# A change to a kernel

A Trainium2 kernel in raw Bass. Each change is traced through the code before it is run; then its result is given, and at the end why.

## The inputs

From the reference program:

~~~python
kernel_name = 'mk_gnn_resnorm_d2_gnn_r8_f34a00'
~~~

The reference program's inputs, by name, type and shape:

~~~text
x: float32 [3125, 1024]
src: int32 [50000]
dst: int32 [50000]
L0_gnn_W: float32 [1024, 1024]
L0_gnn_att_src: float32 [4, 256]
L0_gnn_att_dst: float32 [4, 256]
L0_gnn_bias: float32 [1024]
L1_gnn_rms_w: float32 [1024]
L1_gnn_W_down: float32 [1024, 256]
L1_gnn_Wl: float32 [256, 256]
L1_gnn_Wr: float32 [256, 256]
L1_gnn_att: float32 [4, 64]
L1_gnn_W_up: float32 [256, 1024]
~~~

## The kernel

This version passes the check below. Parts that the changes do not touch are left out, as marked.

~~~python
import concourse.bass as bass
from concourse import mybir
from contextlib import ExitStack
F32 = mybir.dt.float32
I32 = mybir.dt.int32
BF16 = mybir.dt.bfloat16
ALU = mybir.AluOpType
ACT = mybir.ActivationFunctionType
AX = mybir.AxisListType
P = 128
N, E, D, H, C = 3125, 50000, 1024, 4, 256
HID = 256
# ... lines 13 to 15 left out
NT = -(-N // P)
# ... lines 17 to 20 left out
NC = -(-E // P)
# ... lines 22 to 24 left out
U = 4
LOWT = BF16
WN = 64
NW = -(-N // WN)
NWP = 2 * NT
T = -(-(NC + NW - 1) // (2 * U)) * 2 * U
MISS = 4096.0
TB = T // NB
NG = T // U
NGC = -(-NC // U)
RINGC = 64
GU = 5
NU = NG // GU
# ... lines 38 to 46 left out
PARTS = 3
W9 = 2 * H + 1
# ... lines 49 to 51 left out
def wait(eng, sem, value):
    if not isinstance(value, int) or value > 0:
        eng.wait_ge(sem, value)
class Chain:
    def __init__(self, eng, sem, per=0, base=0):
        self.eng, self.sem, self.per, self.base, self.k = eng, sem, per, base, 0
# ... lines 58 to 64 left out
def pipelined(eng, n, stages, ahead=4, ring=2, unroll=1, stops=()):
    last = n + max(lag for lag, _ in stages)
    first = ahead + -ahead % ring
    body = ring * unroll
    count = max(0, (n - first) // body)
    def turns(v0, v1):
        for v in range(v0, min(v1, last)):
            for lag, f in stages:
                t = v - lag
                if 0 <= t < n:
                    f(t, t % ring, t // ring)
    turns(0, first)
    at, end = first, first + count * body
    for stop, act in [*stops, (end, None)]:
        assert at <= stop <= end and (stop - first) % body == 0
        if stop > at:
            with eng.Fori(0, (stop - at) // body) as i:
                for par in range(body):
                    for lag, f in stages:
                        c = at + par - lag
                        f(body * i + c, c % ring, unroll * i + c // ring)
        at = stop
        if act:
            act()
    turns(end, last)
def bc(ap, shape):
    return ap.to_broadcast(shape)
class StepTiles:
    def __init__(self, eng, dtab, name, steps=U, tiles=NT):
        self.eng, self.dtab, self.steps, self.tiles = eng, dtab, steps, tiles
        self.regs = [eng.alloc_register(f"{name}_d{j}") for j in range(steps)]
    def load(self, g):
        self.eng.reg_load(self.regs, self.dtab[0:1, bass.ds(g * self.steps, self.steps)])
        return [self.eng.snap(r, min_val=0, max_val=self.tiles - 1) for r in self.regs]
# ... lines 99 to 102 left out
    def wait(self, sem, value):
        if isinstance(value, int) and value <= 0:
            return
        self.pool.wait_ge(sem, value)
        self.pool.reg_alu(self.bound, self.bound, self.rows - 1, ALU.min)
    def rows_of(self, out, table, idx):
        return self.pool.indirect_dma_start(out, None, table, bass.IndirectOffsetOnAxis(ap=idx, axis=0),
                                            bounds_check=self.bound, oob_is_err=False)
# ... lines 111 to 115 left out
def order_edges(nc, sem, psum, dst, src, dst_t, src_t, bound, load_weights, arena,
                constants):
    assert KEY_BLOCKS * KEYS == E and ROW * 125 == E
    with ExitStack() as ph:
        def sb(name, shape, dt=F32):
            return ph.enter_context(nc.sbuf_tensor("order_" + name, shape, dt))
# ... lines 122 to 241 left out
def gnn_kernel(nc, x, src, dst, w0, att_s, att_d, bias, rms_w, w_down, wl, wr, att1, w_up, out):
# ... lines 243 to 247 left out
    xp_t = nc.dram_tensor("xp_table", ((NT - 1) * P + WN, D), F32, kind="Internal").ap()
    x1_t = nc.dram_tensor("x1_table", (NP, D), F32, kind="Internal").ap()
    xe_t = nc.dram_tensor("edge_rows", (NG, P, U * XLW), F32, kind="Internal").ap()
    xl_t = nc.dram_tensor("xl_table", (NP, XLW), F32, kind="Internal").ap()
    top = ExitStack()
    def sem(name):
        return top.enter_context(nc.semaphore(name))
# ... lines 255 to 258 left out
    with top:
        def keep(name, shape, dt=F32):
            return top.enter_context(nc.sbuf_tensor(name, shape, dt))
        ident = keep("ident", [P, P])
        iotar = keep("iotar", [P, P])
        pidx = keep("pidx", [P, 1])
        ldst = keep("ldst", [P, T])
        wdst = keep("wdst", [P, T])
        isrc = keep("isrc", [P, T], I32)
        csrc = keep("csrc", [P, T], I32)
        isfirst = keep("isfirst", [P, T])
        tabs = keep("tabs", [P, T], I32)
        dtab, wtab, ctab, tick = tabs[0:1, :], tabs[32:33, :], tabs[64:65, :], tabs[96:97, :]
        rs_f = keep("rs_f", [TB, NB, P], LOWT)
        rs_b = keep("rs_b", [TB, NB, P], LOWT)
        pen = keep("pen", [TB, NB, P], LOWT)
        lead = [keep(f"lead_{d}", [TB, NB, P], LOWT) for d in "fb"]
        any_f = keep("any_f", [H, T])
        any_b = keep("any_b", [H, T])
        w9 = keep("w9", [P, T, W9])
        acc = keep("acc", [P, NT, D])
# ... lines 280 to 289 stand in the diff
        s_xp = sem("p1_xp")
        FIRST_K = 4
        with ExitStack() as ph:
            def sb(name, shape, dt=F32):
                return ph.enter_context(nc.sbuf_tensor(name, shape, dt))
            w9f = w9[:].rearrange("p t n -> p (t n)")
            atts, attd = w9f[:, 0:D], w9f[:, D:2 * D]
            NJ = 4
            junk = w9f[:, 2 * D:2 * D + NJ * C].rearrange("p (j n) -> p j n", j=NJ)
            NPAIR = -(-NT // 2)
            GROUPS, COLS = 4, 32
            QUADS = [range(q, min(q + GROUPS, NPAIR)) for q in range(0, NPAIR, GROUPS)]
            aT = w9f[:, 0:len(QUADS) * 2 * P].rearrange("p (q n) -> p q n", q=len(QUADS))
            W_FIRST = 3
            HALF = 4 * GROUPS
            assert 5 * KEYS + EC <= (NT - 1) * D
# ... lines 306 to 319 left out
            lasti, lastf, lastw = isrc[0:1, 0:NC], wdst[0:1, 0:NC], isfirst[0:1, 0:NC]
            iotc = any_f[0:1, 0:NC]
            ones = any_b[0:1, 0:P]
            iotf = zacc[0:1].rearrange("p t n -> p (t n)")[:, 0:T]
            ioti, ioty, less = tabs[:, 0:NC], csrc[0:1, :], ldst[0:TB, 0:NC]
            wa = nt0[:].rearrange("p t i n -> p (t i n)")[:, 0:2 * KD * COLS].bitcast(F32)\
# ... lines 326 to 329 left out
            assert NPAIR * 2 * P >= 2 * D + NJ * C
# ... lines 331 to 380 left out
            def load_x(sp, pairs):
                for p in pairs:
                    if p == NPAIR - 1:
                        sp.dma_start(acc[0:N_LAST, 2 * p, :], x[p * 2 * P:N, :]).then_inc(s_xi[p], 16)
# ... lines 385 to 388 left out
            def constants(pool):
# ... lines 390 to 392 left out
                nc.gpsimd.memset(acc[:, NT - 1, :], 0.0).then_inc(s_pad, 1)
                nc.gpsimd.memset(ident[:], 0.0).then_inc(s_ident, 1)
# ... lines 395 to 397 left out
                nc.gpsimd.iota(ioti, pattern=[[WN, NC]], base=0, channel_multiplier=0).then_inc(s_iota, 1)
                pool.wait_ge(s_iota, 1)
                nc.gpsimd.tensor_copy(iotc, ioti[0:1, :]).then_inc(s_iota, 1)
                nc.gpsimd.iota(stepi[:], pattern=[[WN * TB, NB]], base=0, channel_multiplier=WN).then_inc(s_iota, 1)
# ... lines 402 to 405 left out
                nc.gpsimd.tensor_copy(iotar[:], ioti[:, 0:P]).then_inc(s_iota, 1)
# ... lines 407 to 413 left out
            order_edges(nc, sem, psum, dst, src, dst_t, src_t, bound, load_weights, acc[:].rearrange("p t n -> p (t n)"),
# ... lines 415 to 440 left out
            with nc.Block() as block:
# ... lines 442 to 486 left out
                def _(act):
                    def evict(t):
                        act.wait_ge(s_tr, t + 1)
                        r = t % 2
                        nc.scalar.activation(acc[:, t, :], psum[:, 2 * r:2 * r + 2].rearrange("p b n -> p (b n)"),
                                             ACT.Copy).then_inc(s_xT, 1)
                    def take_a(q):
                        act.wait_ge(s_am, q + 1)
                        n = min(2 * P, (NT - 2 * GROUPS * q) * P)
                        nc.scalar.activation(aT[:, q, 0:n], psum[:, 4 + 2 * (q % 2), 0:n], ACT.Copy).then_inc(s_ac, 1)
# ... lines 497 to 507 left out
                    nc.scalar.activation(ldst[:], psum[:, 4, 0:T], ACT.Copy).then_inc(s_tq, 1)
                    nc.scalar.activation(wdst[:], psum[:, 7, 0:T], ACT.Copy).then_inc(s_tq, 1)
# ... lines 510 to 513 left out
                def _(pe):
# ... lines 515 to 526 left out
                    def products_a(q):
                        if q == 0:
                            pe.wait_ge(s_wa, 1)
                        tiles = min(2 * QUADS[q][-1] + 2, NT)
                        pe.wait_ge(s_xT, tiles)
# ... lines 532 to 545 left out
                    def sums(i):
# ... lines 547 to 576 left out
                def _(dve):
# ... lines 578 to 620 left out
                    link(nc.vector.scalar_tensor_tensor(out=dneg[:], in0=ci[:], scalar=float(WN), in1=step128[:],
                                                        op0=ALU.mult, op1=ALU.subtract))
                    link(nc.vector.tensor_scalar(di[:], dneg[:], -1.0 / WN, None, ALU.mult))
                    link(nc.vector.tensor_scalar_min(dcl[:], di[:], float(NW - 1)))
# ... lines 625 to 632 left out
                    link(nc.vector.scalar_tensor_tensor(out=toff[:], in0=toff[:], scalar=float(WN), in1=dneg[:],
                                                        op0=ALU.mult, op1=ALU.add))
                    dve.wait_ge(s_cs, 1)
                    nc.vector.tensor_copy(chi[:].rearrange("p q j -> p (q j)"), psum[:, 5, 0:NGC * U])
# ... lines 637 to 645 left out
                    link(nc.vector.scalar_tensor_tensor(out=val, in0=wrow, scalar=float(WN), in1=val,
# ... lines 647 to 660 left out
                    nc.vector.tensor_copy(af[:], bc(lead_f[:, :, P - 1:P], [TB, NB, H]))
                    nc.vector.tensor_copy(ab[:], bc(val[:, :, 0:1], [TB, NB, H])).then_inc(s_lw, 1)
# ... lines 663 to 670 left out
                    link(nc.vector.tensor_copy(nt0[:, :, 0, :], nodes))
                    link(nc.vector.tensor_copy(as0[:, :, 0, :], a_sum))
                    for i in range(1, PARTS):
                        link(nc.vector.tensor_tensor(nodes, nodes, nt0[:, :, i - 1, :], ALU.subtract))
                        link(nc.vector.tensor_tensor(a_sum, a_sum, as0[:, :, i - 1, :], ALU.subtract))
                        link(nc.vector.tensor_copy(nt0[:, :, i, :], nodes))
                        link(nc.vector.tensor_copy(as0[:, :, i, :], a_sum))
                    dve.wait_ge(s_tp, 1)
                    nc.vector.tensor_copy(isrc[:], psum[:, 5, 0:T]).then_inc(s_tq, 1)
                    nc.vector.tensor_copy(isfirst[:], psum[:, 6, 0:T]).then_inc(s_tq, 1)
                    dve.wait_ge(s_tp, 2)
                    nc.vector.tensor_copy(wtab, psum[0:1, 7, 0:T])
                    nc.vector.scalar_tensor_tensor(out=ctab, in0=psum[0:1, 7, 0:T], scalar=-1.0, in1=iotf,
                                                   op0=ALU.mult, op1=ALU.add)
# ... lines 685 to 691 stand in the diff
        rows = w_sb[:].rearrange("p (g j) n -> p g j n", g=2)
        with ExitStack() as ph:
            def sb(name, shape, dt=F32):
                return ph.enter_context(nc.sbuf_tensor(name, shape, dt))
            xp_st = sb("xp_st", [P, 2, D])
            bias_bc = sb("bias_bc", [P, D])
            lt = sb("lt_bc", [P, GU, U, P], BF16)
            onehot_t = sb("onehot_t", [P, 2, U, P], BF16)
            at_dst = sb("at_dst", [P, GU, U, 2 * H])
            esum = sb("esum", [P, 2, U, H])
            low_bc = sb("low_bc", [P, GU, U, P], BF16)
            onehot_low = sb("onehot_low", [P, 2, U, P], BF16)
            onehot_hi = sb("onehot_hi", [P, 2, U, NT])
# ... lines 705 to 708 left out
            v, sv, fw, bw = (acc[0:TB, KEPT + 2 * i:KEPT + 2 * i + 2, :].rearrange("p t (b h e) -> p (t b) h e", b=2, h=H)
                             for i in range(4))
            assert NB == 4 and KEPT + 8 < NU and GU * NU == NG
            s_bias = sem("p1_bias")
            s_xe = sem("p1_xe")
            s_xs = [sem(f"p1_xs{i}") for i in range(2)]
# ... lines 715 to 730 left out
            def pairs(eng, unit):
# ... lines 732 to 736 left out
                for u in range(2 * (PICK_UNITS // 2), NU):
                    unit(u, u % 2, u)
            with nc.Block() as block:
                @block.sync
                def _(sp):
                    sp.dma_start(bias_bc[:], bias.partition_broadcast(P)).then_inc(s_bias, 16)
                    def store_xp(u, s, m):
                        sp.wait_ge(s_xe, u + 1)
                        sp.dma_start(xp_t[bass.ds(u * P, P), :], xp_st[:, s, :]).then_inc(s_xs[s], 16)
                    pipelined(sp, NT - 1, [(0, store_xp)], 2, 2)
                    sp.wait_ge(s_xe, NT)
                    for i in range(2):
                        sp.dma_start(xp_t[(NT - 1) * P:(NT - 1) * P + WN, i * 512:(i + 1) * 512],
                                     xp_st[WN * i:WN * (i + 1), 0, 0:512]).then_inc(s_last_xp, 16)
                @block.scalar
                def _(act):
# ... lines 753 to 771 left out
                    act.wait_ge(s_xp, NU)
# ... lines 773 to 782 left out
                    def take_weights(b):
                        act.wait_ge(scan["t4"], b + 1)
                        nc.scalar.activation(w9[:, b * TB:(b + 1) * TB, 0:H].rearrange("p t h -> p h t"),
                                             psum[:, 4 + 2 * (b % 2), 0:H * TB].rearrange("p (h t) -> p h t", h=H),
                                             ACT.Copy).then_inc(s_wv, 1)
# ... lines 788 to 797 left out
                def _(pe):
                    tiles = StepTiles(pe, dtab, "p1")
# ... lines 800 to 848 left out
                    pe.wait_ge(s_lg, NG)
# ... lines 850 to 895 left out
                def _(dve):
# ... lines 897 to 901 left out
                    def onehots(g, i, s, m):
                        dve.wait_ge(s_lt[i], loaded(i, m))
                        wait(dve, s_pg, g - 1)
                        nc.vector.tensor_scalar(onehot_t[:, s].rearrange("p j e -> p (j e)"),
                                                lt[:, i].rearrange("p j e -> p (j e)"), pidx[:], None,
                                                ALU.is_equal).then_inc(s_ot, 1)
# ... lines 908 to 911 left out
                    def logits(g, i, s):
                        cs = chunks.load(g)
                        dve.wait_ge(s_at, g + 1)
                        dve.wait_ge(s_hd, min(g + 1, NGC) if isinstance(g, int) else g + 1)
# ... lines 916 to 923 left out
                    def compare_sources(q, i, s, m):
                        dve.wait_ge(s_lt[i], loaded(i, m))
                        wait(dve, s_hp, q - 1)
                        nc.vector.tensor_scalar(onehot_low[:, s].rearrange("p j e -> p (j e)"),
                                                low_bc[:, i].rearrange("p j e -> p (j e)"), pidx[:], None,
                                                ALU.is_equal).then_inc(s_hl, 1)
                        nc.vector.tensor_tensor(
                            onehot_hi[:, s], bc(iotar[:, 0:NT].unsqueeze(1), [P, U, NT]),
                            bc(chi[:, bass.ds(q, 1), :].rearrange("p a j -> p (a j)").unsqueeze(2), [P, U, NT]),
                            ALU.is_equal).then_inc(s_hh, 1)
                    def pick_sources(q, s):
# ... lines 935 to 937 left out
                        nc.vector.tensor_tensor(
                            picked[:], psum[:, 6 + s, 0:U * NT * H].rearrange("p (j t h) -> p j t h", j=U, t=NT),
                            bc(onehot_hi[:, s].unsqueeze(3), [P, U, NT, H]), ALU.mult).then_inc(s_hm, 1)
# ... lines 941 to 944 left out
                    def evict_xp(u, r, m):
# ... lines 946 to 948 left out
                        wait(dve, s_xs[r], 16 * m)
# ... lines 950 to 986 left out
                    for b in range(NB):
                        dve.wait_ge(scan["t1"], b + 1)
                        nc.vector.tensor_tensor(v[:, b], psum[0:TB, 4 + b, :].rearrange("p (h e) -> p h e", h=H),
                                                bc(pen[:, b, :].unsqueeze(1), [TB, H, P]), ALU.add).then_inc(s_vd, 1)
# ... lines 991 to 1023 left out
                    def first_weights(b):
                        dve.wait_ge(scan["t4"], b + 1)
                        nc.vector.tensor_tensor(w9[:, b * TB:(b + 1) * TB, H:2 * H].rearrange("p t h -> p h t"),
                                                psum[:, 5 + 2 * (b % 2), 0:H * TB].rearrange("p (h t) -> p h t", h=H),
                                                bc(isfirst[:, b * TB:(b + 1) * TB].unsqueeze(1), [P, H, TB]), ALU.mult)\
# ... lines 1029 to 1037 left out
                            shift(b - 2, back[b - 2])
                    evict_xp(23, 1, 11)
                    first_weights(0)
                    dve.wait_ge(scan["m"], NB)
                    for b in range(1, NB):
                        first_weights(b)
                        if b < NB - 1:
                            nc.vector.memset(acc[:, KEPT + 2 + 2 * b:KEPT + 4 + 2 * b, :], 0.0)
                    dve.wait_ge(s_xp, NT)
                    dve.wait_ge(s_xs[0], 16 * 12)
                    for i in range(2):
                        half = slice(WN * i, WN * (i + 1))
                        last = nc.vector.tensor_tensor(xp_st[half, 0, 0:512], psum[half, 0, :],
# ... lines 1051 to 1072 stand in the diff
                    gather.wait(s_last_xp, 32)
                    for i in range(T):
                        g, j = i // U, i % U
                        if i == 2 * U:
                            gather.wait(s_clr, 1)
                        gather.wait(s_mm, i - 3 * U + 1)
# ... lines 1079 to 1143 stand in the diff
        SUMS = NWP * 2 * HS
        SUMS0 = 4 * NB * H * P
        acc1, acc1_odd = (accf[:, SUMS0 + i * SUMS:SUMS0 + (i + 1) * SUMS].rearrange("p (w h n) -> p w h n", w=NWP, h=2) for i in range(2))
        with ExitStack() as ph:
            def sb(name, shape, dt=F32):
                return ph.enter_context(nc.sbuf_tensor(name, shape, dt))
            zn = sb("zn", [P, NT, W9])
            wd = sb("wd", [P, KD, HID])
            rmsw = sb("rmsw", [P, KD])
            wlr = sb("wlr", [P, KH, 2 * XLW])
            att_bc = sb("att_bc", [P, HID])
            noself = sb("noself", [P, NT])
            wself = sb("wself", [P, NT, H])
# ... lines 1157 to 1161 left out
            g0 = w9[:].rearrange("p t n -> p (t n)")[:, 0:3 * D].rearrange("p (s n) -> p s n", s=3)
# ... lines 1163 to 1177 left out
            both = sb("both", [P, H])
            att_lin = w9[:].rearrange("p t n -> p (t n)")[:, 3 * D:3 * D + HID]
# ... lines 1180 to 1188 left out
            def slots(s, m):
                return s % 2, 3 * m + s // 2, s % 3, 2 * m + s // 3
            with nc.Block() as block:
                @block.gpsimd
                def _(pool):
# ... lines 1194 to 1197 left out
                    def store_x1(t, s, m):
                        s2, m2, s3, m3 = slots(s, m)
                        order.wait(S["x1"], t + 1)
                        pool.dma_start(x1_t[bass.ds(t * P, P), :], y[:, s3, :]).then_inc(s_x1s[s3], 16)
                    def store_xl(t, s, m):
                        s2, m2, s3, m3 = slots(s, m)
                        order.wait(S["sf"], t + 1)
                        pool.dma_start(xl_t[bass.ds(t * P, P), :], xls[:, s2, 0:XLW]).then_inc(s_xls[s2], 16)
                    pipelined(pool, NT, [(3, store_x1), (6, store_xl)], AHEAD, 6)
                @block.sync
                def _(sp):
                    def load_sums(t, s, m):
                        s2, m2, s3, m3 = slots(s, m)
# ... lines 1211 to 1216 left out
                    def load(t, s, m):
                        s2, m2, s3, m3 = slots(s, m)
                        wait(sp, S["mv"], t - 2)
                        if isinstance(t, int) and t == 0:
                            sp.wait_ge(S["clr"], 1)
                        rows, xp_rows = (N_LAST, WN) if isinstance(t, int) and t == NT - 1 else (P, P)
                        sp.dma_start(xpt[0:xp_rows, s3, :], xp_t[bass.ds(t * P, xp_rows), :]).then_inc(s_ld[s3], 16)
                        for r0, r1 in LAST_PARTS if rows == N_LAST else ((0, P),):
                            sp.dma_start(xin[r0:r1, s3, :], x[bass.ds(t * P + r0, r1 - r0), :]).then_inc(s_ld[s3], 16)
# ... lines 1226 to 1242 left out
                def _(act):
                    act.wait_ge(S["z"], 1)
                    act.wait_ge(S["clr"], 3)
                    def divide(t, s, m):
                        s2, m2, s3, m3 = slots(s, m)
                        act.wait_ge(s_g[s3], 64 * m3 + 64)
# ... lines 1249 to 1253 left out
                    def deviation(t, s, m):
                        s2, m2, s3, m3 = slots(s, m)
                        act.wait_ge(S["mv"], t + 1)
                        nc.scalar.activation(sd[:, s2:s2 + 1], mv[:, s2, 1:2], ACT.Sqrt, bias=eps[:, 0:1])                          .then_inc(S["sd"], 1)
                    def normalise(t, s, m):
                        s2, m2, s3, m3 = slots(s, m)
# ... lines 1260 to 1264 left out
                    def take_xT(t, s, m):
                        s2, m2, s3, m3 = slots(s, m)
                        act.wait_ge(S["tr"], t + 1)
                        wait(act, S["hp"], t - 1)
                        nc.scalar.activation(xT[:, s2].rearrange("p k n -> p (k n)"),
                                             psum[:, 2 * s2:2 * s2 + 2].rearrange("p a b -> p (a b)"),
                                             ACT.Copy).then_inc(S["xT"], 1)
                    def take_hT(t, s, m):
                        s2, m2, s3, m3 = slots(s, m)
                        act.wait_ge(S["ht"], t + 1)
                        wait(act, S["lr"], t - 1)
                        nc.scalar.activation(hT[:, s2].rearrange("p k n -> p (k n)"), psum[:, 5, 0:HID],
                                             ACT.Copy).then_inc(S["hT"], 1)
                    def take_xlr(t, s, m):
                        s2, m2, s3, m3 = slots(s, m)
# ... lines 1280 to 1282 left out
                        nc.scalar.activation(xls[:, s2, :], psum[:, 6, 0:XLW], ACT.Copy).then_inc(S["xlr"], 1)
                        nc.scalar.activation(xr[:, bass.ds(t, 1), 0:XLW].rearrange("p a n -> p (a n)"),
                                             psum[:, 7, 0:XLW], ACT.Copy).then_inc(S["xlr"], 1)
# ... lines 1286 to 1288 left out
                def _(pe):
# ... lines 1290 to 1295 left out
                    def transposes(t, s, m):
                        s2, m2, s3, m3 = slots(s, m)
# ... lines 1298 to 1303 left out
                    def down(t, s, m):
                        s2, m2, s3, m3 = slots(s, m)
# ... lines 1306 to 1311 left out
                    def transposes_h(t, s, m):
                        s2, m2, s3, m3 = slots(s, m)
# ... lines 1314 to 1318 left out
                    def left_right(t, s, m):
                        s2, m2, s3, m3 = slots(s, m)
# ... lines 1321 to 1332 left out
                def _(dve):
                    sums = Chain(dve, sem("n_zc"))
                    dve.wait_ge(S["zt"], 1)
                    sums(nc.vector.tensor_copy(zn[:].rearrange("p t n -> p (t n)"), psum[:, 0, 0:NT * W9]))
                    divisor(nc, sums, zn[:], noself, wself, rz, sw, 0.0).then_inc(S["z"], 1)
# ... lines 1338 to 1359 left out
                    def combine(t, s, m):
                        s2, m2, s3, m3 = slots(s, m)
                        linkB.tile(t)
                        wait(dve, S["tr"], t - 2)
                        wait(dve, s_x1s[s3], 16 * m3)
                        dve.wait_ge(S["y0"], t + 1)
                        dve.wait_ge(s_ld[s3], 32 * m3 + (48 if isinstance(t, int) and t == NT - 1 else 32))
# ... lines 1367 to 1380 left out
                    def factors(t, s, m):
                        s2, m2, s3, m3 = slots(s, m)
# ... lines 1383 to 1388 left out
                    def rms(t, s, m):
                        s2, m2, s3, m3 = slots(s, m)
                        dve.wait_ge(S["sr"], t + 1)
                        nc.vector.reciprocal(rr[:, s2:s2 + 1], sr[:, s2:s2 + 1]).then_inc(S["rr"], 1)
                    def scale_h(t, s, m):
                        s2, m2, s3, m3 = slots(s, m)
# ... lines 1395 to 1399 left out
                    def self_logit(t, s, m):
                        s2, m2, s3, m3 = slots(s, m)
# ... lines 1402 to 1420 left out
        with ExitStack() as ph:
            def sb(name, shape, dt=F32):
                return ph.enter_context(nc.sbuf_tensor(name, shape, dt))
# ... lines 1424 to 1435 left out
            s_r = [sem(f"q_r{i}") for i in range(2)]
# ... lines 1437 to 1446 left out
            with nc.Block() as block:
                @block.gpsimd
                def _(pool):
                    gather = PoolGather(pool, N, bound)
                    for g in range(NGC + 2):
                        if g >= 2:
                            gather.wait(s_r[g % 2], 64 * (g // 2))
                            gather.wait(s_fetched, g - 2)
                            nc.gpsimd.memset(tick[:, g - 2:g - 1], 0).then_inc(s_fetched, 1)
                        if g < NGC:
# ... lines 1457 to 1460 left out
                            for c in range(g * U, (g + 1) * U):
                                gather.rows_of(rows[:, c % RINGC, :], xl_t, csrc[:, c:c + 1]).then_inc(s_r[g % 2], 16)
                @block.sync
                def _(sp):
# ... lines 1465 to 1468 left out
                    def store_rows(g, s, m):
# ... lines 1470 to 1475 left out
                        sp.wait_ge(s_fetched, sp.snap(group_of, min_val=0, max_val=NGC - 1) + 1)
# ... lines 1477 to 1481 left out
                    for i in range(4):
                        sp.wait_ge(s_xe[i], 64 * (-(-(NG - i) // 4)))
                @block.scalar
                def _(act):
                    act.dma_start(att_bc[:], att1.rearrange("h c -> (h c)").partition_broadcast(P)).then_inc(s_att, 16)
                    def load(g, s, m):
                        wait(act, s_ot, g - (LTR - 1))
                        act.dma_start(lt[:, s].rearrange("p j e -> p (j e)"),
                                      local_t[bass.ds(g * U, U), :].rearrange("j e -> (j e)").partition_broadcast(P))\
                           .then_inc(s_lt[s], 16)
# ... lines 1492 to 1494 left out
                    def self_logits(g, s, m):
                        s2 = s % 2
                        act.wait_ge(s_pg, g + 1)
                        nc.scalar.activation(w9[:, bass.ds(g * U, U), 0:2 * H], psum[:, 4 * s2:4 * s2 + 4, HID:XRW],
                                             ACT.Copy).then_inc(s_sc, 1)
                    for g in range(LTR):
                        load(g, g, 0)
                    for p, k in casts:
# ... lines 1503 to 1505 left out
                        nc.scalar.activation(xr_parts[:, t0:t1, k, :], xr[:, t0:t1, :], ACT.Copy).then_inc(s_cast, 1)
                    def take_self(b):
                        act.wait_ge(scan["t1"], scan.base["t1"] + b + 1)
                        nc.scalar.activation(sv[:, b].rearrange("p (k h) e -> p k (h e)", k=2), psum[0:TB, 2:4, 0:2 * P], ACT.Copy).then_inc(scan["sv"], 1)
# ... lines 1510 to 1512 left out
                def _(pe):
                    tiles = StepTiles(pe, dtab, "q1")
# ... lines 1515 to 1518 left out
                    def group(g, s2, m):
                        ds = tiles.load(g)
                        cs = chunks.load(g)
                        for j in range(U):
                            pe.reg_alu(slot[j], chunks.regs[j], RINGC - 1, ALU.bitwise_and)
                        ss = [pe.snap(r, min_val=0, max_val=RINGC - 1) for r in slot]
                        pe.reg_alu(last_group, chunks.regs[U - 1], 2, ALU.logical_shift_right)
                        pe.reg_alu(group_of, last_group, 0, ALU.max)
                        done = pe.snap(group_of, min_val=0, max_val=NGC - 1) + 1
                        pe.wait_ge(s_ot, g + 1)
                        if isinstance(g, int):
                            for p, (t0, t1) in enumerate(PIECES):
                                if t0 * 2 // U == g:
                                    pe.wait_ge(s_cast, ready[p])
                        wait(pe, s_pd, g - 1)
                        for j in range(U):
                            for k in range(PARTS):
                                nc.tensor.matmul(psum[:, 4 * s2 + j, 0:XRW], onehot_t[:, s2, j, :],
                                                 xr_parts[:, bass.ds(ds[j], 1), k, :].rearrange("p a n -> p (a n)"),
                                                 start=(k == 0), stop=False)
                        pe.wait_ge(s_fetched, done)
                        for j in range(U):
                            last = nc.tensor.matmul(psum[:, 4 * s2 + j, 0:XLW], ident[:],
                                                    rows[:, bass.ds(ss[j], 1), :].rearrange("p a n -> p (a n)"),
                                                    start=False, stop=True)
                        last.then_inc(s_pg, 1)
# ... lines 1545 to 1558 left out
                def _(dve):
                    def onehots(g, s, m):
                        dve.wait_ge(s_lt[s], 16 * m + 16)
                        wait(dve, s_pg, g - 1)
                        nc.vector.tensor_scalar(onehot_t[:, s % 2].rearrange("p j e -> p (j e)"),
                                                lt[:, s].rearrange("p j e -> p (j e)"), pidx[:], None,
                                                ALU.is_equal).then_inc(s_ot, 1)
# ... lines 1566 to 1618 left out
        with ExitStack() as ph:
            def sb(name, shape, dt=F32):
                return ph.enter_context(nc.sbuf_tensor(name, shape, dt))
# ... lines 1622 to 1624 left out
            s_r = [sem(f"r_r{i}") for i in range(3)]
            def load_rows(sp, g, s):
                sp.dma_start(rows[:, s].rearrange("p (a j) n -> p a (j n)", a=2),
                             xe_t.rearrange("(g a) p n -> g a p n", a=2)[bass.ds(g, 1)]
                             .rearrange("g a p n -> p (g a) n")).then_inc(s_r[s], 16)
            FIRST = 3
            def first_loads(sp):
# ... lines 1632 to 1634 left out
                for a in range(2):
                    sp.dma_start(xl_in[WN * a:WN * (a + 1)],
                                 xl_t[:, a * P:(a + 1) * P].rearrange("(w n) c -> n w c", n=WN)).then_inc(s_last[1], 16)
# ... lines 1638 to 1643 left out
            onehot = accf[:, 0:2 * U4 * WN].rearrange("p (s j n) -> p s j n", s=2, j=U4)
            assert 2 * U4 * WN <= SUMS0
            msg = sb("msg8", [P, 2, U2, H, HS])
            s_o, s_mp, s_ma, s_mm, s_acc = (sem("r_" + n) for n in "o mp ma mm acc".split())
# ... lines 1648 to 1651 left out
            with nc.Block() as block:
                @block.sync
                def _(sp):
                    def load(g, s, m):
                        if isinstance(g, int) and g < FIRST:
                            return
                        wait(sp, s_ma, (g - 2) * U2)
                        wait(sp, s_mp, g - 2)
                        load_rows(sp, g, s)
                    pipelined(sp, NG2, [(0, load)], 3, 3)
                @block.gpsimd
                def _(pool):
                    waits = PoolGather(pool, N, bound)
                    def weigh(g, s, m):
                        r, m3, s = s % 3, 2 * m + s // 3, s % 2
# ... lines 1667 to 1675 left out
                def _(act):
                    def weights(g, s, m):
                        r, m3, s = s % 3, 2 * m + s // 3, s % 2
                        wait(act, s_mm, (g - 1) * U2)
                        nc.scalar.activation(msg[:, s, :, :, HD:HS],
                                             w9[:, bass.ds(g * U2, U2), 0:2 * H].rearrange("p j (k h) -> p j h k", k=2),
                                             ACT.Copy)
                        act.wait_ge(s_r[r], 16 * m3 + 16)
                        for j in range(U2):
                            for h in range(POOL_HEADS, H):
                                last = nc.scalar.activation(
                                    msg[:, s, j, h, 0:HD], rows[:, r, j, h * HD:(h + 1) * HD], ACT.Copy,
                                    scale=w9[:, bass.ds(g * U2 + j, 1), h:h + 1].rearrange("p a b -> p (a b)"))
                            last.then_inc(s_ma, 1)
                    pipelined(act, NG2, [(0, weights)], 6, 6)
                @block.tensor
                def _(pe):
                    def group(g, s, m):
                        u, first, s = s // 2, (s % 2) * U2, s % 2
                        pe.wait_ge(s_o, 2 * m + u + 2)
                        pe.wait_ge(s_mp, g + 1)
                        for j in range(U2):
                            pe.wait_ge(s_ma, g * U2 + j + 1)
                            if j == U2 - 1:
                                wait(pe, s_acc, g * U2 + SHARED + 1)
                            elif j == SHARED:
                                wait(pe, s_acc, g * U2)
                            else:
                                wait(pe, s_acc, g * U2 + j - 7)
                            bank, c = sums_of(j)
                            for a in range(2):
                                last = nc.tensor.matmul(psum[WN * a:WN * (a + 1), bank, c:c + 2 * HS], onehot[:, u, first + j, :],
                                                        msg[:, s, j, 2 * a:2 * a + 2, :].rearrange("p h n -> p (h n)"),
                                                        start=True, stop=True)
                            last.then_inc(s_mm, 1)
                    pipelined(pe, NG2, [(0, group)], 4, 4)
                @block.vector
                def _(dve):
                    tiles = StepTiles(dve, wtab, "r1", U4, NW)
                    nc.vector.tensor_copy(nodes_row, iotar[:, 0:WN]).then_inc(s_o, 1)
                    dve.wait_ge(s_o, 1)
                    def build(u, s, m, steps=U4):
                        wait(dve, s_mm, (u - 1) * U4)
                        nc.vector.tensor_tensor(
                            onehot[:, s, 0:steps], bc(nodes_row.unsqueeze(1), [P, steps, WN]),
                            bc(wdst[:, bass.ds(u * U4, steps)].unsqueeze(2), [P, steps, WN]), ALU.is_equal).then_inc(s_o, 1)
                    def add(u, s, m):
                        windows = tiles.load(u)
                        for j in range(U4):
                            add_step(u * U4 + j, j, windows[j])
                    def add_step(i, j, window):
                        dve.wait_ge(s_mm, i + 1)
                        wait(dve, s_acc, i - 1)
                        sums = acc1_odd if j % 2 else acc1
                        av = sums[:, bass.ds(window, 1)].rearrange("p a h n -> p (a h n)")
                        bank, c = sums_of(j % U2)
# ... lines 1732 to 1740 left out
        with ExitStack() as ph:
            def sb(name, shape, dt=F32):
                return ph.enter_context(nc.sbuf_tensor(name, shape, dt))
# ... lines 1744 to 1756 left out
            F = {n: sem("f_" + n) for n in "z eps zc own_w own_e own g tr gT up s mv sd D rs o".split()}
            s_out = [sem(f"f_out{i}") for i in range(2)]
            AHEAD = 8
            with nc.Block() as block:
# ... lines 1761 to 1846 left out
                def _(dve):
                    sums = Chain(dve, F["zc"])
# ... lines 1849 to 1895 left out
def weigh_edges(nc, scan, tag, psum, w9, ident, isfirst, rs_f, rs_b, lead, pen, any_f, any_b, sums,
                first_rows, buffers, early, s_vd):
    with ExitStack() as ph:
        def sb(name, shape, dt=F32):
            return ph.enter_context(nc.sbuf_tensor(f"{tag}_{name}", shape, dt))
# ... lines 1901 to 2028 left out
~~~

## The check

Each version is built for the chip and then run in the instruction-level simulator with its race detector on. The run must end, and the outputs must be finite and agree with the reference within bounds. A version can fail by a data race, a semaphore race, a deadlock, NaN or inf, wrong values, a read of memory that it has not written, or a refusal by the build. The simulator fills memory that was never written with NaN and refuses most reads of bytes that still belong to an earlier tile.

## Change 1, to the kernel above

~~~diff
--- before.py
+++ after.py
@@ -280,10 +280,11 @@
         zacc = keep("zacc", [P, NWP, W9])
         front = top.enter_context(ExitStack())
         w_sb = front.enter_context(nc.sbuf_tensor("w0_sb", [P, KD, D], F32))
-        ga = front.enter_context(nc.sbuf_tensor("ga", [P, NGC * U, H], F32))
-        nt0 = front.enter_context(nc.sbuf_tensor("nt0", [P, NT, PARTS, 2 * H], BF16))
-        as0 = front.enter_context(nc.sbuf_tensor("as0", [P, NT, PARTS, H], BF16))
-        chi = front.enter_context(nc.sbuf_tensor("chi", [P, NGC, U], F32))
+        lookups = top.enter_context(ExitStack())
+        ga = lookups.enter_context(nc.sbuf_tensor("ga", [P, NGC * U, H], F32))
+        nt0 = lookups.enter_context(nc.sbuf_tensor("nt0", [P, NT, PARTS, 2 * H], BF16))
+        as0 = lookups.enter_context(nc.sbuf_tensor("as0", [P, NT, PARTS, H], BF16))
+        chi = lookups.enter_context(nc.sbuf_tensor("chi", [P, NGC, U], F32))
         xT_all = acc[:].rearrange("p t (k n) -> p t k n", k=KD)
         bound = nc.gpsimd.alloc_register("row_bound")
         psum = top.enter_context(nc.psum_tensor("banks", [P, 8, 512], F32))
@@ -685,7 +686,7 @@
                     nc.vector.tensor_copy(dtab, psum[0:1, 6, 0:T])
         scan = ScanSems(sem)
         s_clr = sem("rows_cleared")
-        s_zero = sem("sums_cleared")
+        s_cleared = sem("sums_cleared")
         s_r = [[sem(f"p2_r{i}_{j}") for j in range(U)] for i in range(3)]
         s_last_xp = sem("p1_last_xp")
         assert N_LAST <= WN and NT % 2
@@ -1051,22 +1052,29 @@
                                                        bias_bc[half, i * 512:(i + 1) * 512], ALU.add)
                     last.then_inc(s_xe, 1)
                     scan.end(link.k)
+        lookups.close()
         with ExitStack() as ph:
             def sb(name, shape, dt=F32):
                 return ph.enter_context(nc.sbuf_tensor(name, shape, dt))
+            BUFS = 3
+            BANKS = 6
+            assert 3 * U % BANKS == 0
             rows_c = sb("rows0_c", [P, 1, U, D])
             slots = [rows[:, 0], rows[:, 1], rows_c[:, 0]]
-            onehot = sb("onehot0", [P, 2, U, WN])
-            wone = sb("wone", [P, 2, U, H, WN])
+            onehot = sb("onehot0", [P, BUFS, U, WN])
+            wone = sb("wone", [P, BUFS, U, H, WN])
             accw = acc[:].rearrange("p t (w n) -> p (t w) n", w=2)
             s_o = sem("p2_o")
             s_pa = sem("p2_pa")
             s_mm = sem("p2_mm")
             s_acc = sem("p2_acc")
+            s_z = sem("p2_z")
+            WEIGHTS = 7
+            assert BANKS <= WEIGHTS and NWP * W9 <= 512
             with nc.Block() as block:
                 @block.gpsimd
                 def _(pool):
-                    nc.gpsimd.memset(acc[:, NU:NT, :], 0.0).then_inc(s_zero, 1)
+                    nc.gpsimd.memset(acc[:, NU:NT, :], 0.0).then_inc(s_cleared, 1)
                     gather = PoolGather(pool, N, bound)
                     for i in range(2):
                         gather.wait(s_xs[i], 16 * ((NT - 1) // 2))
@@ -1079,65 +1087,75 @@
                         gather.rows_of(slots[g % 3][:, j, :], xp_t, isrc[:, i:i + 1]).then_inc(s_r[g % 3][j], 16)
                 @block.scalar
                 def _(act):
-                    def weights(g, s, m):
-                        s = s % 2
-                        act.wait_ge(s_o, g + 1)
+                    def weights(g, r, m):
+                        act.wait_ge(s_o, 2 * g + 2)
                         for j in range(U):
-                            wait(act, s_mm, (g - 2) * U + j + 1)
-                            for h in range(H):
-                                last = nc.scalar.activation(wone[:, s, j, h, :], onehot[:, s, j, :], ACT.Copy,
+                            for h in range(1, H):
+                                last = nc.scalar.activation(wone[:, r, j, h, :], onehot[:, r, j, :], ACT.Copy,
                                                             scale=w9[:, bass.ds(g * U + j, 1), h:h + 1].rearrange("p a b -> p (a b)"))
                             last.then_inc(s_pa, 1)
-                    pipelined(act, NG, [(0, weights)], 6, 6)
+                    pipelined(act, NG, [(0, weights)], 3, 3)
                 @block.tensor
                 def _(pe):
-                    def group(g, s, m):
-                        r, m3, s = s % 3, 2 * m + s // 3, s % 2
+                    windows = StepTiles(pe, wtab, "p2_w", U, NW)
+                    column = [pe.alloc_register(f"p2_column{j}") for j in range(U)]
+                    def group(g, r, m):
+                        windows.load(g)
+                        for j in range(U):
+                            pe.reg_alu(column[j], windows.regs[j], W9, ALU.mult)
+                        columns = [pe.snap(c, min_val=0, max_val=(NW - 1) * W9) for c in column]
                         for j in range(U):
                             i = g * U + j
-                            pe.wait_ge(s_r[r][j], 16 * m3 + 16)
+                            bank = (r * U + j) % BANKS
+                            pe.wait_ge(s_r[r][j], 16 * m + 16)
                             pe.wait_ge(s_pa, i + 1)
-                            wait(pe, s_acc, i - 3)
+                            wait(pe, s_acc, i - BANKS + 1)
                             for k in range(2):
                                 for a in range(2):
                                     h = 2 * a + k
-                                    nc.tensor.matmul(psum[WN * a:WN * (a + 1), j, k * C:(k + 1) * C],
-                                                     wone[:, s, j, h, :], slots[r][:, j, h * C:(h + 1) * C],
+                                    nc.tensor.matmul(psum[WN * a:WN * (a + 1), bank, k * C:(k + 1) * C],
+                                                     wone[:, r, j, h, :], slots[r][:, j, h * C:(h + 1) * C],
                                                      start=True, stop=True)
-                            nc.tensor.matmul(psum[0:WN, 4 + j, 0:W9], onehot[:, s, j, :],
+                            nc.tensor.matmul(psum[0:WN, WEIGHTS, bass.ds(columns[j], W9)], onehot[:, r, j, :],
                                              w9[:, bass.ds(i, 1), :].rearrange("p a n -> p (a n)"),
-                                             start=True, stop=True).then_inc(s_mm, 1)
-                    pipelined(pe, NG, [(0, group)], 6, 6)
+                                             start=False, stop=False).then_inc(s_mm, 1)
+                    def add_zeros(start, stop):
+                        return nc.tensor.matmul(psum[0:WN, WEIGHTS, 0:NWP * W9], ident[:, 0:WN],
+                                                zacc[:].rearrange("p t n -> p (t n)"), start=start, stop=stop)
+                    add_zeros(True, False)
+                    pipelined(pe, NG, [(0, group)], 3, 3)
+                    add_zeros(False, True).then_inc(s_z, 1)
                 @block.vector
                 def _(dve):
                     tiles = StepTiles(dve, wtab, "p2", U, NW)
-                    def group(g, s, m, build=True, add=True):
-                        if add:
-                            ds = tiles.load(g - 1)
+                    def build(g, r, m):
+                        wait(dve, s_mm, (g - BUFS + 1) * U)
+                        nc.vector.tensor_tensor(
+                            onehot[:, r], bc(iotar[:, 0:WN].unsqueeze(1), [P, U, WN]),
+                            bc(wdst[:, bass.ds(g * U, U)].unsqueeze(2), [P, U, WN]), ALU.is_equal).then_inc(s_o, 1)
+                        dve.wait_ge(s_o, 2 * g + 1)
+                        nc.vector.tensor_tensor(
+                            wone[:, r, :, 0, :], onehot[:, r],
+                            bc(w9[:, bass.ds(g * U, U), 0:1], [P, U, WN]), ALU.mult).then_inc(s_o, 1)
                         if isinstance(g, int) and g == 1:
-                            dve.wait_ge(s_zero, 1)
+                            nc.vector.memset(rows_c[:], 0.0).then_inc(s_clr, 1)
+                    def add(g, r, m):
+                        ds = tiles.load(g)
+                        if isinstance(g, int) and g == 0:
+                            dve.wait_ge(s_cleared, 1)
                         for j in range(U):
-                            if add:
-                                i = (g - 1) * U + j
-                                dve.wait_ge(s_mm, i + 1)
-                                wait(dve, s_acc, i)
-                                av = accw[:, bass.ds(ds[j], 1), :].rearrange("p a n -> p (a n)")
-                                zv = zacc[0:WN, bass.ds(ds[j], 1), :].rearrange("p a n -> p (a n)")
-                                nc.vector.tensor_tensor(zv, psum[0:WN, 4 + j, 0:W9], zv, ALU.add)
-                                nc.vector.tensor_tensor(av, psum[:, j, :], av, ALU.add).then_inc(s_acc, 1)
-                            if build and j == 0:
-                                wait(dve, s_mm, (g - 1) * U)
-                                wait(dve, s_pa, (g - 1) * U)
-                                nc.vector.tensor_tensor(
-                                    onehot[:, s], bc(iotar[:, 0:WN].unsqueeze(1), [P, U, WN]),
-                                    bc(wdst[:, bass.ds(g * U, U)].unsqueeze(2), [P, U, WN]), ALU.is_equal).then_inc(s_o, 1)
-                                if isinstance(g, int) and g == 0:
-                                    for i in range(2):
-                                        dve.wait_ge(s_xs[i], 16 * ((NT - 1) // 2))
-                                    dve.wait_ge(s_last_xp, 32)
-                                    nc.vector.memset(rows_c[:], 0.0).then_inc(s_clr, 1)
-                    pipelined(dve, NG, [(0, lambda g, s, m: group(g, s, m, True, not (isinstance(g, int) and g == 0)))], unroll=2)
-                    group(NG, 0, NG // 2, False, True)
+                            i = g * U + j
+                            bank = (r * U + j) % BANKS
+                            dve.wait_ge(s_mm, i + 1)
+                            wait(dve, s_acc, i)
+                            av = accw[:, bass.ds(ds[j], 1), :].rearrange("p a n -> p (a n)")
+                            nc.vector.tensor_tensor(av, psum[:, bank, :], av, ALU.add).then_inc(s_acc, 1)
+                    for i in range(2):
+                        dve.wait_ge(s_xs[i], 16 * ((NT - 1) // 2))
+                    dve.wait_ge(s_last_xp, 32)
+                    pipelined(dve, NG, [(0, build), (2, add)], 3, 3)
+                    dve.wait_ge(s_z, 1)
+                    nc.vector.tensor_copy(zacc[0:WN].rearrange("p t n -> p (t n)"), psum[0:WN, WEIGHTS, 0:NWP * W9])
         front.close()
         accf = acc[:].rearrange("p t n -> p (t n)")
         xr = accf[:, 0:NT * XRW].rearrange("p (t n) -> p t n", n=XRW)
~~~

### Trace

1. The diff in order.
- Allocation: `ga`, `nt0`, `as0`, `chi` move from `front` to a new stack `lookups`; `w_sb` stays in `front`.
- `s_zero` becomes `s_cleared`, at its creation, the Pool memset and the DVE wait.
- `lookups.close()` comes before the phase. `onehot` and `wone` get 3 slots. New are `BANKS = 6`, `WEIGHTS = 7` and `s_z`.
- ACT scales heads 1 to 3 only and waits for `s_o` at 2g+2.
- PE loads windows, multiplies by W9, rotates banks 0 to 5, and accumulates the 9-column sums in bank 7 between two `add_zeros`.
- DVE splits into `build` (lag 0) and `add` (lag 2), makes head 0 of `wone`, and copies bank 7 to `zacc` at the end.

2. Constants: NT=25, NC=391, NW=49, NWP=50, T=440, NG=110, NGC=98, W9=9. `NWP * W9` is 450, so one 512-column bank holds it. `3 * U % BANKS` is 12 % 6 = 0.

3. Pipelines. With ahead 3 and ring 3, `first`=3, `body`=3, `count`=107//3=35, `end`=108. ACT and PE run 0..2, 3..107, then 108..109. For DVE `last`=112: v=0 builds 0; v=1 builds 1; v=2 builds 2 and adds 0. The loop has c=1,2,3 for add, so r is 1,2,0 and g is 3i+c. The tail v=108..111 builds 108 and 109 and adds 106..109. Every group is built and added once.

4. Can `build` overwrite a slot in use? Build(3) writes slot 0 after `s_mm` ≥ 4, meaning group 0 is multiplied. Build(50) waits for 192, groups 0..47; slot 2 last held group 47. ACT's read of `onehot` for the old group came before its `s_pa` increment, and PE waited for that before raising `s_mm`. The removed DVE wait on `s_pa` is therefore covered by PE. ACT's own writes to `wone` follow `s_o` ≥ 2g+2, which DVE raises only after that same `s_mm` wait, so its removed `s_mm` wait is covered too.

5. Within a group, DVE reads `onehot` right after writing it. The Trainium skill's VectorE page warns that the DRAIN does not make this safe; `dve.wait_ge(s_o, 2 * g + 1)` stands between. Values are 1,2 for g=0 and 3,4 for g=1, all raised by DVE in order. PE reads DVE's head 0 after `s_pa`, raised by ACT after `s_o` ≥ 2g+2, so that write is ordered. ACT and DVE write different head planes.

6. Numbered banks. `(r * U + j) % BANKS` equals i % 6, since 12 steps are a whole number of rotations. PE at i waits for `s_acc` ≥ i-5, so step i-6 has been added: i=6 needs 1, i=439 needs 434. DVE reads bank i % 6 after `s_mm` ≥ i+1. PE can write at most the other five banks meanwhile, so no bank is shared.

7. Deadlock? Add(0) needs `s_mm` 1..4, which need builds and gathers of group 0. Gathers of groups 0 and 1 fill `rows` freely; i=8 waits for `s_clr`, raised in build(1), which has no positive `s_mm` wait. DVE's earlier waits are on stores issued in the former block. Before build(v), adds through v-3 are done, so its (v-2)*4 is already met. Gather i=12 waits for `s_mm` ≥ 1, and slot reuse follows multiplication. `s_r` is 16m+16 with m=g//3: g=109 gives r=1, m=36, 592, against 37 gathers. No cycle appears.

8. Memory under the new buffers. The released tensors take 6272+1200+600+1568 = 9640 bytes. If the frame simply moves down, `rows_c` (16384) reaches about 6,700 bytes into the old `xp_st` (8192), and `onehot` starts there. Could build(0) overwrite rows whose stores to DRAM are still reading? The waits on both `s_xs` and on `s_last_xp` ≥ 32 now stand before the whole pipeline, so even the first `onehot` write follows them. `wone` covers former `bias_bc`, `lt` and neighbours; ACT's first write follows `s_o`, raised after these waits. The space needed falls: 9640 bytes are freed against 1024+4096 added.

9. Do engines order across blocks? `add_zeros(True, False)` writes bank 7 with no wait, while DVE's `first_weights` read bank 7 for odd b at the end of the former block. The kernel relies on a block boundary already: Pool clears `acc[:, NU:NT, :]`, formerly `xT_all` tiles read by PE, as its first instruction with no wait. That supports boundary ordering, which also covers DVE's new read of ACT's `w9` head 0 and PE's reads of `ident`, `zacc` and `wtab`.

10. Bank 7 accumulation. The first `add_zeros` has start True over 450 columns of partitions 0..63. By the Trainium skill's PSUM page it clears the bits of that bank and its two quadrants, then sets them on those columns. Later matmuls with `start=False` add on their 9 columns, also when a window recurs. `start=True` in banks 0..5 touches only those banks. The column is window*9, at most 432, ending at 441, inside 450. The new register product is integer and small. `zacc` flattened as (t n) has the same index.

11. Contents of `zacc`. PE now contracts all 128 partitions of `zacc`, where the old DVE add used only `zacc[0:WN]`. Row 0 formerly held `iotf`, so the old sums required a clear of the lower half after the setup; its line is left out. Whether it also covers partitions 64..127 cannot be read here; if it does not, this matmul reads memory that the kernel has not written, which fails the check. The tensor is declared over P partitions, and nothing printed shows a partial clear.

12. The end. `add_zeros(False, True)` rereads the still unchanged `zacc`, then raises `s_z`. PE matmuls complete in order, so DVE's bank 7 read and its write to `zacc[0:WN]` follow every accumulation and both `zacc` reads. The copy replaces the former running sums, with the zero start included.

13. `add` for g=0 waits for `s_cleared`, so acc tiles 22..24 are cleared before use; each add waits for `s_acc` ≥ i, keeping its read after write. No printed line still uses `s_zero`. PE takes 8 more registers plus snapshots; the printed lines give no limit.

14. Forecast: no failure follows from the printed lines. The riskiest new access is DVE's early `onehot` write over former `xp_st`, closed by `dve.wait_ge(s_last_xp, 32)` and the `s_xs` waits hoisted before `pipelined`. What remains open is the upper half of `zacc` and the register count, so a pass is expected with some reserve.

Verdict before the run: it passes the check (chance of passing: 82 in 100).

### Result

The version passed the check.

## Why change 1 passed

A near version failed with a data race:

~~~text
PsumBankConflict: PSUM bank conflict (core 0): PE WRITE(banks) and the earlier DVE READ(banks) both use PSUM bank 6, partitions 0-31, and nothing orders them: the earlier instruction is DVE instruction #1622 and engine PE is only synchronized with DVE instructions through #1616.
Prior Instruction I-12939 : DVE TensorTensor out=[dt.float32@zacc_set:R[DVE_tmp_12944][[450, 64], [1, 9]]] in=[dt.float32@banks_set+3072:[[4096, 64], [1, 9]], dt.float32@zacc_set:R[DVE_tmp_12944][[450, 64], [1, 9]]] op=AluOpType.add 
[cut]
~~~

From that version to this one (the hunks that bear on the fault; one other is left out):

~~~diff
--- before.py
+++ after.py
@@ -1069,11 +1069,11 @@
             s_mm = sem("p2_mm")
             s_acc = sem("p2_acc")
-            def banks(r, j):
-                b = (r * U + j) % BANKS
-                return b, psum[0:WN, BANKS + b % 2, (b // 2) * 16:(b // 2) * 16 + W9]
+            s_z = sem("p2_z")
+            WEIGHTS = 7
+            assert BANKS <= WEIGHTS and NWP * W9 <= 512
             with nc.Block() as block:
                 @block.gpsimd
                 def _(pool):
-                    nc.gpsimd.memset(acc[:, NU:NT, :], 0.0).then_inc(s_zero, 1)
+                    nc.gpsimd.memset(acc[:, NU:NT, :], 0.0).then_inc(s_cleared, 1)
                     gather = PoolGather(pool, N, bound)
                     for i in range(2):
@@ -1098,8 +1098,14 @@
                 @block.tensor
                 def _(pe):
+                    windows = StepTiles(pe, wtab, "p2_w", U, NW)
+                    column = [pe.alloc_register(f"p2_column{j}") for j in range(U)]
                     def group(g, r, m):
+                        windows.load(g)
+                        for j in range(U):
+                            pe.reg_alu(column[j], windows.regs[j], W9, ALU.mult)
+                        columns = [pe.snap(c, min_val=0, max_val=(NW - 1) * W9) for c in column]
                         for j in range(U):
                             i = g * U + j
-                            bank, sums = banks(r, j)
+                            bank = (r * U + j) % BANKS
                             pe.wait_ge(s_r[r][j], 16 * m + 16)
                             pe.wait_ge(s_pa, i + 1)
@@ -1111,8 +1117,13 @@
                                                      wone[:, r, j, h, :], slots[r][:, j, h * C:(h + 1) * C],
                                                      start=True, stop=True)
-                            nc.tensor.matmul(sums, onehot[:, r, j, :],
+                            nc.tensor.matmul(psum[0:WN, WEIGHTS, bass.ds(columns[j], W9)], onehot[:, r, j, :],
                                              w9[:, bass.ds(i, 1), :].rearrange("p a n -> p (a n)"),
-                                             start=True, stop=True).then_inc(s_mm, 1)
+                                             start=False, stop=False).then_inc(s_mm, 1)
+                    def add_zeros(start, stop):
+                        return nc.tensor.matmul(psum[0:WN, WEIGHTS, 0:NWP * W9], ident[:, 0:WN],
+                                                zacc[:].rearrange("p t n -> p (t n)"), start=start, stop=stop)
+                    add_zeros(True, False)
                     pipelined(pe, NG, [(0, group)], 3, 3)
+                    add_zeros(False, True).then_inc(s_z, 1)
                 @block.vector
                 def _(dve):
@@ -1132,13 +1143,11 @@
                         ds = tiles.load(g)
                         if isinstance(g, int) and g == 0:
-                            dve.wait_ge(s_zero, 1)
+                            dve.wait_ge(s_cleared, 1)
                         for j in range(U):
                             i = g * U + j
-                            bank, sums = banks(r, j)
+                            bank = (r * U + j) % BANKS
                             dve.wait_ge(s_mm, i + 1)
                             wait(dve, s_acc, i)
                             av = accw[:, bass.ds(ds[j], 1), :].rearrange("p a n -> p (a n)")
-                            zv = zacc[0:WN, bass.ds(ds[j], 1), :].rearrange("p a n -> p (a n)")
-                            nc.vector.tensor_tensor(zv, sums, zv, ALU.add)
                             nc.vector.tensor_tensor(av, psum[:, bank, :], av, ALU.add).then_inc(s_acc, 1)
                     for i in range(2):
@@ -1146,4 +1155,6 @@
                     dve.wait_ge(s_last_xp, 32)
                     pipelined(dve, NG, [(0, build), (2, add)], 3, 3)
+                    dve.wait_ge(s_z, 1)
+                    nc.vector.tensor_copy(zacc[0:WN].rearrange("p t n -> p (t n)"), psum[0:WN, WEIGHTS, 0:NWP * W9])
         front.close()
         accf = acc[:].rearrange("p t n -> p (t n)")
~~~

The change could most easily have broken at the PSUM banks, since PE now runs up to five steps ahead of DVE. `wait(pe, s_acc, i - BANKS + 1)` proves only that step i-6 has been added. That suffices for the large products, because each of six successive steps has its own bank, 0 to 5.

The near version let DVE add each step's 9 columns while PE ran ahead, but kept them in `psum[0:WN, BANKS + b % 2, ...]`. Six steps thus shared banks 6 and 7. With b=0, DVE reads bank 6, while PE may write b=2 into other columns of bank 6 under a wait that does not cover that read. The message shows it: `banks_set+3072` is 6 × 512, the start of bank 6, and PE is synchronized only through DVE #1616 while the read is #1622. Which PE step collided is likely one of the next even-b steps; the cut message does not name it.

The deciding rule is in the message and the PSUM page: two engines must be ordered per bank and quadrant, disjoint columns included. Here the per-step sums accumulate in bank 7 with `start=False`. DVE reads that bank in this phase only after `dve.wait_ge(s_z, 1)`, which the last PE matmul raises. The copy into `zacc` is then ordered too.

On a chip. No chip run of this version is shown, and a pass in the simulator leaves that open.

The trace in hindsight. The forecast was right. Step 6 decided it for banks 0 to 5, with the five-step lead counted correctly, and steps 10 and 12 for bank 7. The pass settles the doubts of steps 11 and 13 for the simulator: no NaN from partitions 64 to 127 of `zacc` reached an output, and the build accepted the 8 added registers. Step 11 rested on a left-out clear, step 8 on an assumed stack layout, and step 9 inferred block ordering from the Pool clear. The trace named no second fault.

To carry over. When a PE/DVE ring is deepened, check that every PSUM output of a step, small side sums included, has a bank that the ring's wait covers, or is read only after PE's last write. Separate columns of one bank do not separate two engines.
